# A change to a kernel

A Trainium2 kernel in raw Bass. Each change is traced through the code before it is run; then its result is given, and at the end why.

## The inputs

From the reference program:

~~~python
kernel_name = 'mk_gnn_preln_d2_gnn_r8_868b84'
~~~

The reference program's inputs, by name, type and shape:

~~~text
x: float32 [10000, 64]
src: int32 [160000]
dst: int32 [160000]
edge_attr_64: float32 [160000, 64]
L0_gnn_encW: float32 [64, 64]
L0_gnn_encb: float32 [64]
L0_gnn_eencW: float32 [64, 64]
L0_gnn_eencb: float32 [64]
L0_gnn_convW1: float32 [4, 64, 128]
L0_gnn_convb1: float32 [4, 128]
L0_gnn_convLnG: float32 [4, 128]
L0_gnn_convLnB: float32 [4, 128]
L0_gnn_convW2: float32 [4, 128, 64]
L0_gnn_convb2: float32 [4, 64]
L0_gnn_t: float32 [4]
L0_gnn_normG: float32 [4, 64]
L0_gnn_normB: float32 [4, 64]
L0_gnn_linW: float32 [64, 64]
L0_gnn_linb: float32 [64]
L1_gnn_WQ: float32 [64, 64]
L1_gnn_bQ: float32 [64]
L1_gnn_WK: float32 [64, 64]
L1_gnn_bK: float32 [64]
L1_gnn_WE: float32 [64, 64]
L1_gnn_bE: float32 [64]
L1_gnn_WV: float32 [64, 64]
L1_gnn_bV: float32 [64]
~~~

## The kernel

This version passes the check below. Parts that the changes do not touch are left out, as marked.

~~~python
from contextlib import ExitStack
import concourse.bass as bass
from concourse import mybir
N, E, D = 10000, 160000, 64
L, H = 4, 8
P = 128
EP = E // P
T = 25
NCH = EP // T
NPAIR = NCH // 2
NP = 125
NJ = N // NP
G = 8
NG = NJ // G
NGP = NG // 2
W = T + 1
WM = T + 2
HB = 128
HR = -(-N // HB)
BIG = 1.0e30
EPS, LN_EPS = 1e-7, 1e-5
C = 2
GATH = 16 * T
NGATH = 16 * G
INV_SQRT_HD = (D // H) ** -0.5
F32, I32, BF16 = mybir.dt.float32, mybir.dt.int32, mybir.dt.bfloat16
ALU, ACT, AX = mybir.AluOpType, mybir.ActivationFunctionType, mybir.AxisListType
def gnn_kernel(nc, a, out):
    ctx = ExitStack()
    with ctx:
        def sb(name, shape, dt=F32):
            return ctx.enter_context(nc.sbuf_tensor(name, shape, dt))
        def sem(name):
            return ctx.enter_context(nc.semaphore(name))
        def dram(name, shape, dt=F32):
            return nc.dram_tensor(name, shape, dt, kind="Internal").ap()
        def flat(t):
            return t[:, :, :].rearrange("p a b -> p (a b)")
        def groups(t, c):
            return t.rearrange("p (g c) -> p g c", c=c)
        xtab = dram("xtab", (N, D))
        kvtab = dram("kvtab", (N, 2 * D))
        qtab = dram("qtab", (N, D))
# ... lines 44 to 57 stand in the diff
        linw = sb("linw", [D + 1, D])
        kvqw = sb("kvqw", [D + 1, 3 * D])
        w1 = sb("w1", [D + 1, L * 2 * D])
        w1m = sb("w1m", [D + 1, L])
        w2 = sb("w2", [2 * D, L * D])
        b2 = sb("b2", [NP, L * D])
        w2m = sb("w2m", [2 * D, L])
        b2m = sb("b2m", [NP, L])
# ... lines 66 to 71 left out
        attr = [sb(f"attr{s}", [D + 1, T * P]) for s in range(2)]
        idx = [sb(f"idx{s}", [P, T], I32) for s in range(2)]
        kvg = [sb(f"kvg{s}", [P, T, 2 * D]) for s in range(2)]
        rows = [sb(f"rows{s}", [P, T, 2 * D]) for s in range(2)]
        zbuf = sb("zbuf", [P, D, T])
        mbuf = [sb(f"mbuf{s}", [P, D, T]) for s in range(2)]
        lbuf = sb("lbuf", [P, D, WM])
        flagx = sb("flagx", [P, D, WM])
        smax = sb("smax", [P, D, WM])
        wbuf = sb("wbuf", [P, D, T])
        ebuf = sb("ebuf", [P, D, W])
        fbuf = sb("fbuf", [P, D, W])
        mebuf = sb("mebuf", [P, D, W])
        dscan = sb("dscan", [P, D, W])
        nscan = sb("nscan", [P, D, W])
# ... lines 87 to 103 left out
        headnd = sb("headnd", [P, 2 * D])
        rcar = sb("rcar", [P, D])
        ab = sb("ab", [P, 2, D])
# ... lines 107 to 113 stand in the diff
        kvq = [groups(flat(rows[s])[0:NP, 2 * G * D:5 * G * D], 3 * D) for s in range(2)]
        recd = groups(flat(zbuf)[0:NP, 0:G * D], D)
        h0 = groups(flat(zbuf)[0:NP, G * D:2 * G * D], D)
        h0T = sb("h0T", [D + 1, G * P])
        sqb = groups(flat(mbuf[0])[0:NP, 0:2 * G * D], 2 * D)
        hn = groups(flat(mbuf[1])[0:NP, 0:2 * G * D], 2 * D)
        hrT = flat(wbuf)[:, 0:G * P]
        lnx = groups(flat(dscan)[0:NP, 0:G * D], D)
# ... lines 122 to 124 left out
        PS = ctx.enter_context(nc.psum_tensor("PS", [P, 4096], F32))
        ea = [PS[:, s * 2048:s * 2048 + T * D].rearrange("p (t c) -> p t c", c=D) for s in range(2)]
        psT = PS[0:D, 0:G * P].rearrange("p (g c) -> p g c", c=P)
        psH = PS[0:NP, 1024:2048].rearrange("p (g c) -> p g c", c=2 * D)
        psN = PS[:, 2048:3072].rearrange("p (g c) -> p g c", c=P)
        psX = PS[0:NP, 3072:3072 + G * D].rearrange("p (g c) -> p g c", c=D)
# ... lines 131 to 163 stand in the diff
        x_v = a["x"].rearrange("(p j) c -> p j c", p=NP)
        out_v = out.rearrange("(p j) c -> p j c", p=NP)
        xtab_v = xtab.rearrange("(p j) c -> p j c", p=NP)
        kvtab_v = kvtab.rearrange("(p j) c -> p j c", p=NP)
        qtab_v = qtab.rearrange("(p j) c -> p j c", p=NP)
        nd_v = ndrows[0:E, :].rearrange("(p e) c -> p e c", p=P)
        ms_v = msrows[0:E, :].rearrange("(p e) c -> p e c", p=P)
# ... lines 171 to 181 stand in the diff
        stored = [sem(f"stored{s}") for s in range(2)]
        ea_done, z_done, m_done, l_done, flag_done = (sem(n) for n in "ea_done z_done m_done l_done flag_done".split())
        s_done, w_done, hadd_done, hred_done, hmax_done, cs_done = (
            sem(n) for n in "s_done w_done hadd_done hred_done hmax_done cs_done".split())
        er_done, fr_done, e_done, f_done = (sem(n) for n in "er_done fr_done e_done f_done".split())
        me_done, d_done, n_done, cd_done, cn_done, rows_done = (
            sem(n) for n in "me_done d_done n_done cd_done cn_done rows_done".split())
# ... lines 189 to 195 stand in the diff
        rec_done, agg_done, h0_done, h0T_done, h0c_done, hw1_done, sq_done, ss_done, std_done, rstd_done = (
            sem(n) for n in "rec_done agg_done h0_done h0T_done h0c_done hw1_done sq_done ss_done std_done rstd_done".split())
        hn_done, hnT_done, hr_done, hw2_done, xadd_done = (
            sem(n) for n in "hn_done hnT_done hr_done hw2_done xadd_done".split())
        sq2_done, ss2_done, std2_done, rstd2_done, aff_done, xnew_done = (
            sem(n) for n in "sq2_done ss2_done std2_done rstd2_done aff_done xnew_done".split())
        p_ln, p_std, p_h, p_hT, p_hc, p_x, p_new = (
            sem(n) for n in "p_ln p_std p_h p_hT p_hc p_x p_new".split())
# ... lines 204 to 210 stand in the diff
            sem(n) for n in "q_hT q_hc q_lin q_x1 q_ln q_std q_h q_h2T q_h2c q_kvq q_kc".split())
        qs_in = [sem(f"qs_in{s}") for s in range(2)]
        ms_out = [sem(f"ms_out{s}") for s in range(2)]
        keep_done, qv_done, qsc_done, qc_done, kq_done, sr_done, c1_done, c2_done, ex_done, msg_done, ssc_done, sc_done, ro_done = (
            sem(n) for n in ("keep_done qv_done qsc_done qc_done kq_done sr_done c1_done c2_done ex_done msg_done "
# ... lines 216 to 222 stand in the diff
        LNK = 7
        BRK = 13
        NW = 20
        block = ctx.enter_context(nc.Block())
        held = {e: sem(f"held_{e}") for e in ("sp", "pool", "act", "pe", "dve")}
        def hold(eng, name):
# ... lines 229 to 236 stand in the diff
                (encw[0:D, :], a["encW"]), (encw[D:D + 1, :], a["encb"].unsqueeze(0)),
                (linw[0:D, :], a["linW"]), (linw[D:D + 1, :], a["linb"].unsqueeze(0)),
                (kvqw[0:D, 0:D], a["WK"]), (kvqw[D:D + 1, 0:D], a["bK"].unsqueeze(0)),
                (kvqw[0:D, D:2 * D], a["WV"]), (kvqw[D:D + 1, D:2 * D], a["bV"].unsqueeze(0)),
                (kvqw[0:D, 2 * D:3 * D], a["WQ"]), (kvqw[D:D + 1, 2 * D:3 * D], a["bQ"].unsqueeze(0)),
# ... lines 242 to 247 left out
            assert len(loads) == NW
            for dst, src in loads:
                sp.dma_start(dst, src).then_inc(w_in, 16)
            sp.dma_start(tcol[:, :], a["t"].partition_broadcast(P)).then_inc(w_in, 16)
# ... lines 252 to 287 stand in the diff
                sp.dma_start(xtab_v[:, bass.ds((j * 2 + s) * G, G), :], xnew[s]).then_inc(xnew_out[s], 16)
            with sp.Fori(0, L) as layer:
                with sp.Fori(0, NPAIR) as i:
# ... lines 291 to 318 stand in the diff
                load_x(q, q)
# ... lines 320 to 329 stand in the diff
            with sp.Fori(0, NPAIR) as i:
                for s in range(2):
                    c = sp.snap(i * 2 + s)
                    load_chunk(c, sp.snap(c + L * NCH), sp.snap(i + L * NPAIR), s)
                    sp.wait_ge(qv_done, c + 1)
# ... lines 335 to 354 stand in the diff
        def _(pool):
            pool.sem_inc(q_free, C)
            pool.memset(ident[:, :], 0.0).then_inc(pool_pro, 1)
            pool.memset(tri[:, :], 1.0).then_inc(pool_pro, 1)
            pool.iota(iota_i, pattern=[[1, HB]], base=0, channel_multiplier=0).then_inc(pool_pro, 1)
# ... lines 360 to 367 left out
            with pool.Fori(0, L) as layer:
# ... lines 369 to 382 left out
                pool.indirect_dma_start(headnd[:, :], None, ndrows,
                                        bass.IndirectOffsetOnAxis(ap=hidx[:, :], axis=0)).then_inc(head_in, 16)
                pool.wait_ge(br_dve, layer * BRK + BRK)
                hold(pool, "pool")
                pool.indirect_dma_start(ndrows, bass.IndirectOffsetOnAxis(ap=hidx[:, :], axis=0),
# ... lines 388 to 415 stand in the diff
            pool.indirect_dma_start(qhead[:, :], None, qtab,
                                    bass.IndirectOffsetOnAxis(ap=dsthead[:, :], axis=0)).then_inc(qhead_in, 16)
            with pool.Fori(0, NPAIR) as i:
                for s in range(2):
                    pool.wait_ge(idx_in[s], i * 16 + (16 + 16 * L * NPAIR))
# ... lines 421 to 425 left out
            for s in range(2):
                pool.wait_ge(ms_out[s], 16 * (NPAIR + 1))
            pool.indirect_dma_start(headnd[:, 0:D], None, msrows,
                                    bass.IndirectOffsetOnAxis(ap=hidx[:, :], axis=0)).then_inc(mhead_in, 16)
            pool.wait_ge(b_dve, 3)
# ... lines 431 to 444 stand in the diff
                act.sem_inc(x, C)
# ... lines 446 to 456 stand in the diff
                               start_f[:, bass.ds(c * T + 1, T)].unsqueeze(1).to_broadcast([P, D, T]),
                               ACT.Copy, scale=-BIG).then_inc(flag_done, 1)
                act.wait_ge(m_done, g + 1 + C)
# ... lines 460 to 471 left out
            def store_rows(c, g, u, s):
                act.wait_ge(n_done, g + 1 + C)
                act.wait_ge(stored[s], u * 16 + 16)
                act.activation(rows[s][:, :, 0:D].rearrange("p t c -> p c t"), nscan[:, :, 1:W], ACT.Copy)
                act.activation(rows[s][:, :, D:2 * D].rearrange("p t c -> p c t"), dscan[:, :, 1:W], ACT.Copy).then_inc(rows_done, 1)
                act.wait_ge(rows_done, g + 1 + C)
                act.dma_start(nd_v[:, bass.ds(c * T, T), :], rows[s][:, :, :]).then_inc(stored[s], 16)
            with act.Fori(0, L) as layer:
                g0 = act.snap(layer * NCH)
                u0 = act.snap(layer * NPAIR)
# ... lines 482 to 484 left out
                with act.Fori(0, NPAIR - 1) as i:
                    for s in range(2):
                        c = act.snap(i * 2 + s)
                        g = act.snap(g0 + c)
# ... lines 489 to 496 stand in the diff
                act.wait_ge(br_dve, layer * BRK + 4)
                act.activation(g12[:, :, :], g12[:, :, :], ACT.Exp).then_inc(br_act, 1)
                act.wait_ge(br_dve, layer * BRK + 10)
# ... lines 500 to 508 left out
                def normed():
                    for k in range(G):
                        ins = act.activation(hn[:, k, :], psH[:, k, :], ACT.Copy, scale=rstd[:, k:k + 1])
# ... lines 512 to 584 left out
            with act.Fori(0, NPAIR) as i:
                for s in range(2):
# ... lines 587 to 597 left out
                    act.activation(msout[s].rearrange("p t c -> p c t"), nscan[:, :, 1:W], ACT.Copy).then_inc(ro_done, 1)
                    act.wait_ge(ro_done, c + 1 + C)
                    act.dma_start(ms_v[:, bass.ds(c * T, T), :], msout[s]).then_inc(ms_out[s], 16)
# ... lines 601 to 607 stand in the diff
                    ins = pe.transpose(out[:, k, 0:NP], rows_[:, k, :], ident[0:NP, 0:NP])
                ins.then_inc(last, 1)
            pe.wait_ge(pool_pro, 6)
            pe.wait_ge(w_in, 16 * (NW + 5))
            with pe.Fori(0, NG) as q:
# ... lines 613 to 645 stand in the diff
                pe.transpose(psB, rows[1][:, T - 1, :], ident[:, :]).then_inc(br_pe, 1)
                pe.wait_ge(br_dve, layer * BRK + 6)
                pe.transpose(psA2, rsc[:, 0:P], ident[:, :])
# ... lines 649 to 652 left out
                def times_w1(q):
                    pe.wait_ge(h0c_done, q + 1)
                    for k in range(G):
                        ins = pe.matmul(psH[:, k, :], h0T[:, k * P:k * P + NP], w1[:, bass.ds(layer * (2 * D), 2 * D)], start=True, stop=True)
# ... lines 657 to 660 left out
                def times_w2(q):
# ... lines 662 to 664 left out
                    for k in range(G):
                        ins = pe.matmul(psX[:, k, :], hrT[:, k * P:k * P + NP], w2[:, bass.ds(layer * D, D)], start=True, stop=True)
# ... lines 667 to 687 left out
            def times_lin(q):
# ... lines 689 to 691 left out
                for k in range(G):
                    ins = pe.matmul(psX[:, k, :], h0T[:, k * P:k * P + NP], linw[:, :], start=True, stop=True)
# ... lines 694 to 697 left out
            def times_kvq(q):
# ... lines 699 to 701 left out
                for k in range(G):
                    ins = pe.matmul(psK[:, k, 0:3 * D], hrT[0:D + 1, k * P:k * P + NP], kvqw[:, :], start=True, stop=True)
# ... lines 704 to 725 left out
            pe.wait_ge(ro_done, NCH + C)
            pe.transpose(psA[0:D, :], msout[1][:, T - 1, :], ident[:, :]).then_inc(b_pe, 1)
            pe.wait_ge(b_dve, 1)
            pe.transpose(psB2[:, 0:D], xsc[0:D, 0:P], ident[0:D, 0:D]).then_inc(b_pe, 1)
# ... lines 730 to 736 stand in the diff
                v.sem_inc(o_out[s], 16)
                v.sem_inc(p_out[s], 16)
            chain = sem("dve_chain")
            count = [0, 0]
            def link(ins):
                count[0] += 1
                ins.then_inc(chain, 1)
                v.wait_ge(chain, count[0])
            def signal(ins):
                count[1] += 1
                ins.then_inc(dve_pro, 1)
                v.wait_ge(dve_pro, count[1])
# ... lines 749 to 767 stand in the diff
                v.wait_ge(steps, q * LNK + 1)
                v.tensor_scalar(mu[:, :], mu[:, :], 1.0 / D, None, ALU.mult).then_inc(steps, 1)
                v.wait_ge(steps, q * LNK + 2)
                v.tensor_tensor(lnx, x, mu[:, :].unsqueeze(2).to_broadcast([NP, G, D]), ALU.subtract).then_inc(steps, 1)
                v.wait_ge(steps, q * LNK + 3)
                v.tensor_tensor(lnsq, lnx, lnx, ALU.mult).then_inc(steps, 1)
                v.wait_ge(steps, q * LNK + 4)
                v.tensor_reduce(ss2[:, :], lnsq, AX.X, ALU.add).then_inc(steps, 1)
                v.wait_ge(std_sem, q + 1)
                v.reciprocal(rstd2[:, :], std2[:, :]).then_inc(steps, 1)
                v.wait_ge(steps, q * LNK + 6)
# ... lines 779 to 794 stand in the diff
            link(v.tensor_copy(dst_f, dst_i))
            v.tensor_copy(dsthead[:, :], dst_i[:, 0:1])
            link(v.tensor_copy(col[0], dprev))
            v.tensor_tensor(start_f[:, 1:EP], dst_f[:, 1:EP], dst_f[:, 0:EP - 1], ALU.not_equal)
# ... lines 799 to 807 left out
            v.tensor_copy(hidx[:, :], col[3])
            link(v.tensor_scalar(col[4], col[2], 0.0, None, ALU.is_equal))
            link(v.tensor_tensor(col[5], col[4], cont[:, :], ALU.mult))
            signal(v.tensor_copy(wbc, col[5].to_broadcast([P, P])))
# ... lines 812 to 855 stand in the diff
                v.wait_ge(cs_done, g + C)
                v.tensor_tensor(zbuf[:, :, :], ea[s].rearrange("p t c -> p c t"), xg[s].rearrange("p t c -> p c t"),
                                ALU.add).then_inc(z_done, 1)
# ... lines 859 to 875 left out
            def sums(g, s):
                v.wait_ge(f_done, g + 1 + C)
                v.wait_ge(cn_done, g + C)
                v.tensor_tensor(mebuf[:, :, 1:W], mbuf[s][:, :, :], ebuf[:, :, 1:W], ALU.mult).then_inc(me_done, 1)
                v.wait_ge(rows_done, g + C)
                v.tensor_tensor_scan(flat(dscan), flat(fbuf), flat(ebuf), 0.0, ALU.mult, ALU.add).then_inc(d_done, 1)
                v.wait_ge(me_done, g + 1 + C)
                v.tensor_tensor_scan(flat(nscan), flat(fbuf), flat(mebuf), 0.0, ALU.mult, ALU.add).then_inc(n_done, 1)
                v.wait_ge(d_done, g + 1 + C)
                v.tensor_copy(ebuf[:, :, 0], dscan[:, :, T]).then_inc(cd_done, 1)
                v.wait_ge(n_done, g + 1 + C)
                v.tensor_copy(mebuf[:, :, 0], nscan[:, :, T]).then_inc(cn_done, 1)
            with v.Fori(0, L) as layer:
                g0 = v.snap(layer * NCH)
                u0 = v.snap(layer * NPAIR)
                v.memset(lbuf[:, :, 0:1], -BIG)
                v.memset(ebuf[:, :, 0:1], 0.0)
# ... lines 893 to 900 stand in the diff
                    for s in range(2):
# ... lines 902 to 911 stand in the diff
                def bridge(ins):
                    step[0] += 1
                    ins.then_inc(br_dve, 1)
# ... lines 915 to 1068 left out
def kernel(x, src, dst, edge_attr_64, **w):
# ... lines 1070 to 1073 left out
    ins = {"x": x, "src": src, "dst": dst,
# ... lines 1075 to 1077 left out
        ins[n] = w["L0_gnn_" + n]
    for n in ("WQ", "bQ", "WK", "bK", "WE", "bE", "WV", "bV"):
        ins[n] = w["L1_gnn_" + n]
# ... lines 1081 to 1090 left out
~~~

## The check

Each version is built for the chip and then run in the instruction-level simulator with its race detector on. The run must end, and the outputs must be finite and agree with the reference within bounds. A version can fail by a data race, a semaphore race, a deadlock, NaN or inf, wrong values, a read of memory that it has not written, or a refusal by the build. The simulator fills memory that was never written with NaN and refuses most reads of bytes that still belong to an earlier tile.

## Change 1, to the kernel above

~~~diff
--- before.py
+++ after.py
@@ -44,14 +44,17 @@
         qstart = dram("qstart", (E, D))
         ndrows = dram("ndrows", (E + 1, 2 * D))
         msrows = dram("msrows", (E + 1, D))
-        endtab = dram("endtab", (NP, NJ), I32)
-        starttab = dram("starttab", (NP, NJ), I32)
         cnttab = dram("cnttab", (HR, HB))
         ident = sb("ident", [P, P])
         tri = sb("tri", [P, P])
         start_f = sb("start_f", [P, EP + 1])
         headneg = sb("headneg", [P, EP])
-        x_res = sb("x_res", [NP, NJ * D])
+        x_all = sb("x_all", [P, NJ * D])
+        x_res = x_all[0:NP, :]
+        endix = sb("endix", [NP, NJ], I32)
+        startix = sb("startix", [NP, NJ], I32)
+        counts = sb("counts", [HR, HB])
+        zeros = sb("zeros", [P, T * D // 4])
         eew = sb("eew", [D + 1, D])
         wew = sb("wew", [D + 1, D])
         encw = sb("encw", [D + 1, D])
@@ -107,7 +110,6 @@
         fixed = sb("fixed", [P, 2 * D])
         qhead = sb("qhead", [P, D])
         dsthead = sb("dsthead", [P, 1], I32)
-        nidx = [sb(f"nidx{s}", [NP, G], I32) for s in range(2)]
         nd = [kvg[s][0:NP, 0:G, :] for s in range(2)]
         xold = [groups(flat(rows[s])[0:NP, 0:G * D], D) for s in range(2)]
         xnew = [groups(flat(rows[s])[0:NP, G * D:2 * G * D], D) for s in range(2)]
@@ -131,33 +133,27 @@
         psK = PS[0:NP, 1024:1024 + G * 256].rearrange("p (g c) -> p g c", c=256)
         psA, psB = PS[:, 3712:3840], PS[:, 3840:3968]
         psA2, psB2 = PS[:, 1664:1792], PS[:, 1792:1920]
-        psHist = PS[0:HR, 3584:3584 + HB]
-        psOff = PS[0:NP, 3712:3713]
-        dst_i = flat(kvg[0])[:, 0:EP].bitcast(I32)
-        dst_f = flat(kvg[0])[:, EP:2 * EP]
-        ne_f = flat(kvg[1])[:, 0:EP]
-        tmp_i = flat(kvg[1])[:, EP:2 * EP].bitcast(I32)
-        hi_b = flat(rows[0])[:, 2560:2560 + EP // 2].bitcast(BF16)
-        lo_b = flat(rows[1])[:, 2560:2560 + EP // 2].bitcast(BF16)
+        psHist, psOff = PS[0:HR, 1664:1792], PS[0:NP, 1792:1793]
+        dst_i = flat(wbuf)[:, 0:EP].bitcast(I32)
+        dst_f = flat(mbuf[0])[:, 0:EP]
+        ne_f = flat(mbuf[1])[:, 0:EP]
+        tmp_i = flat(nscan)[:, 0:EP].bitcast(I32)
         iota_i = flat(smax)[:, 0:HB].bitcast(I32)
-        iota_b = flat(smax)[:, HB:HB + HB // 2].bitcast(BF16)
-        zero_b = flat(smax)[:, 2 * HB:2 * HB + HB // 2].bitcast(BF16)
-        pcol_i = flat(smax)[:, 3 * HB:3 * HB + 1].bitcast(I32)
-        col = [flat(smax)[:, 3 * HB + 1 + n:3 * HB + 2 + n] for n in range(8)]
-        dprev = flat(smax)[:, 3 * HB + 16:3 * HB + 17].bitcast(I32)
-        wbc = flat(smax)[:, 4 * HB:5 * HB]
-        oh_lo = [flat(b)[:, 0:T * HB // 2].bitcast(BF16).rearrange("p (t c) -> p t c", c=HB) for b in (ebuf, fbuf)]
-        oh_hi = [flat(b)[:, 0:T * HR // 2 + 1].bitcast(BF16)[:, 0:T * HR].rearrange("p (t c) -> p t c", c=HR)
-                 for b in (nscan, lbuf)]
-        cntbuf = flat(dscan)[0:HR, 0:HB]
-        cnt = flat(smax)[0:NP, 5 * HB:5 * HB + NJ]
-        cum = flat(smax)[0:NP, 6 * HB:6 * HB + NJ]
-        has = flat(smax)[0:NP, 7 * HB:7 * HB + NJ]
-        epos = flat(smax)[0:NP, 8 * HB:8 * HB + NJ]
-        epos_i = flat(smax)[0:NP, 9 * HB:9 * HB + NJ].bitcast(I32)
-        spos = flat(smax)[0:NP, 10 * HB:10 * HB + NJ]
-        spos_i = flat(smax)[0:NP, 11 * HB:11 * HB + NJ].bitcast(I32)
-        nrow = flat(smax)[0:1, 12 * HB:12 * HB + 2 * D]
+        pcol_i = flat(smax)[:, HB:HB + 1].bitcast(I32)
+        dprev = flat(smax)[:, HB + 1:HB + 2].bitcast(I32)
+        col = [flat(smax)[:, HB + 2 + n:HB + 3 + n] for n in range(6)]
+        wbc = flat(smax)[:, 2 * HB:3 * HB]
+        nrow = flat(smax)[0:1, 3 * HB:3 * HB + 2 * D]
+        used = [0]
+        def part(floats):
+            used[0] += floats
+            return x_all[:, used[0] - floats:used[0]]
+        oh_lo = part(T * HB // 2).bitcast(BF16).rearrange("p (t c) -> p t c", c=HB)
+        oh_hi = part(-(-T * HR // 2)).bitcast(BF16)[:, 0:T * HR].rearrange("p (t c) -> p t c", c=HR)
+        hi_b, lo_b = part(EP // 2).bitcast(BF16), part(EP // 2).bitcast(BF16)
+        iota_b = part(HB // 2).bitcast(BF16)
+        cnt, cum, has, epos, spos = (part(NJ)[0:NP, :] for n in range(5))
+        off = part(1)[0:NP, :]
         attrT = a["attrT"].rearrange("k (c m) -> k c m", c=NCH)
         src_v = a["src"].rearrange("(p e) -> p e", p=P)
         dst_v = a["dst"].rearrange("(p e) -> p e", p=P)
@@ -171,11 +167,12 @@
         qst_v = qstart.rearrange("(p e) c -> p (e c)", p=P)
         qst_t = qstart.rearrange("(p e) c -> p e c", p=P)
         cnt_v = cnttab.rearrange("a b -> (a b)")[0:N].rearrange("(p j) -> p j", p=NP)
-        x3 = x_res[:, :].rearrange("p (j c) -> p j c", c=D)
+        x3 = x_res.rearrange("p (j c) -> p j c", c=D)
         w_in, x_in, dst_in = sem("w_in"), sem("x_in"), sem("dst_in")
-        pool_pro, dve_pro, act_pro = sem("pool_pro"), sem("dve_pro"), sem("act_pro")
-        qzero, const_out, cnt_out, cnt_in, tab_out = (sem(n) for n in "qzero const_out cnt_out cnt_in tab_out".split())
-        dp_in, zero_done, onehots, hist, passT, offs = (sem(n) for n in "dp_in zero_done onehots hist passT offs".split())
+        pool_pro, dve_pro = sem("pool_pro"), sem("dve_pro")
+        qzero, const_out, cnt_out, cnt_in = (sem(n) for n in "qzero const_out cnt_out cnt_in".split())
+        dp_in, onehots, hist, counted, tables, passT, offs = (
+            sem(n) for n in "dp_in onehots hist counted tables passT offs".split())
         attr_in = [sem(f"attr_in{s}") for s in range(2)]
         idx_in = [sem(f"idx_in{s}") for s in range(2)]
         gathered = [sem(f"gathered{s}") for s in range(2)]
@@ -189,7 +186,6 @@
         reset_done, bias_done = sem("reset_done"), sem("bias_done")
         tail_done, br_pe, br_dve, br_act = (sem(n) for n in "tail_done br_pe br_dve br_act".split())
         head_in, head_out = sem("head_in"), sem("head_out")
-        nidx_in = [sem(f"nidx_in{s}") for s in range(2)]
         nd_in = [sem(f"nd_in{s}") for s in range(2)]
         xold_in = [sem(f"xold_in{s}") for s in range(2)]
         xnew_out = [sem(f"xnew_out{s}") for s in range(2)]
@@ -204,7 +200,6 @@
         p_out = [sem(f"p_out{s}") for s in range(2)]
         q_in = [sem(f"q_in{s}") for s in range(2)]
         q_free = sem("q_free")
-        q_idx = [sem(f"q_idx{s}") for s in range(2)]
         q_out = [sem(f"q_out{s}") for s in range(2)]
         q_sc = [sem(f"q_sc{s}") for s in range(2)]
         q_hT, q_hc, q_lin, q_x1, q_ln, q_std, q_h, q_h2T, q_h2c, q_kvq, q_kc = (
@@ -216,7 +211,6 @@
                              "ssc_done sc_done ro_done").split())
         qhead_in, a_reset = sem("qhead_in"), sem("a_reset")
         b_pe, b_dve, mhead_in, mhead_out = (sem(n) for n in "b_pe b_dve mhead_in mhead_out".split())
-        o_idx = [sem(f"o_idx{s}") for s in range(2)]
         o_in = [sem(f"o_in{s}") for s in range(2)]
         o_out = [sem(f"o_out{s}") for s in range(2)]
         o_done = sem("o_done")
@@ -229,8 +223,7 @@
             eng.sem_inc(held[name], 1)
         @block.sync
         def _(sp):
-            sp.dma_start(dst_i, dst_v).then_inc(dst_in, 16)
-            sp.dma_start(x_res[:, :], x_v.rearrange("p j c -> p (j c)")).then_inc(x_in, 16)
+            sp.dma_start(x_res, x_v.rearrange("p j c -> p (j c)")).then_inc(x_in, 16)
             loads = [
                 (eew[0:D, :], a["eencW"]), (eew[D:D + 1, :], a["eencb"].unsqueeze(0)),
                 (wew[0:D, :], a["WE"]), (wew[D:D + 1, :], a["bE"].unsqueeze(0)),
@@ -252,36 +245,25 @@
             for dst, src in ((ng, a["normG"]), (nb, a["normB"])):
                 sp.dma_start(dst[:, 0:(L - 1) * D], src[1:L, :].rearrange("l c -> (l c)").partition_broadcast(NP)).then_inc(w_in, 16)
                 sp.dma_start(dst[:, (L - 1) * D:], src[0, :].partition_broadcast(NP)).then_inc(w_in, 16)
+            sp.dma_start(dst_i, dst_v).then_inc(dst_in, 16)
             sp.wait_ge(dve_pro, 1)
             sp.dma_start(dprev[1:P, :], dst_v[0:P - 1, EP - 1:EP], allow_slow_non_contiguous=True).then_inc(dp_in, 16)
             sp.wait_ge(dve_pro, 2)
             sp.dma_start(ndrows[E:E + 1, :], nrow).then_inc(const_out, 16)
             sp.dma_start(msrows[E:E + 1, :], nrow[:, 0:D]).then_inc(const_out, 16)
+            with sp.Fori(0, NGP) as i:
+                for s in range(2):
+                    q = sp.snap(i * 2 + s)
+                    sp.wait_ge(p_new, q + 1 + C)
+                    sp.dma_start(xtab_v[:, bass.ds(q * G, G), :], xnew[s]).then_inc(p_out[s], 16)
             sp.wait_ge(dve_pro, 3)
-            with sp.Fori(0, NCH) as c:
-                sp.dma_start(qst_v[:, bass.ds(c * T * D, T * D)], flat(mebuf)[:, 0:T * D]).then_inc(qzero, 16)
-            with sp.Fori(0, NGP) as i:
-                for s in range(2):
-                    q = sp.snap(i * 2 + s)
-                    sp.wait_ge(p_new, q + 1)
-                    sp.dma_start(xtab_v[:, bass.ds(q * G, G), :], xnew[s]).then_inc(p_out[s], 16)
-            sp.wait_ge(dve_pro, 5)
-            sp.dma_start(cnttab, cntbuf).then_inc(cnt_out, 16)
-            sp.wait_ge(cnt_out, 16)
-            sp.dma_start(cnt, cnt_v).then_inc(cnt_in, 16)
-            sp.wait_ge(dve_pro, 7)
-            sp.dma_start(endtab, epos_i).then_inc(tab_out, 16)
-            sp.dma_start(starttab, spos_i).then_inc(tab_out, 16)
-            sp.wait_ge(tab_out, 32)
             def load_chunk(c, g, u, s):
                 sp.wait_ge(ea_done, g + 1)
                 sp.dma_start(attr[s][0:D, :], attrT[:, c, :]).then_inc(attr_in[s], 16)
                 sp.wait_ge(z_done, g + 1)
                 sp.dma_start(idx[s][:, :], src_v[:, bass.ds(c * T, T)]).then_inc(idx_in[s], 16)
             def load_group(layer, j, s):
-                u = sp.snap(layer * NGP + j)
-                sp.wait_ge(h0_done, u * 2 + s + 1)
-                sp.dma_start(nidx[s][:, :], endtab[:, bass.ds((j * 2 + s) * G, G)]).then_inc(nidx_in[s], 16)
+                sp.wait_ge(h0_done, layer * NG + (j * 2 + s + 1))
                 sp.dma_start(xold[s], xtab_v[:, bass.ds((j * 2 + s) * G, G), :]).then_inc(xold_in[s], 16)
             def store_group(layer, j, s):
                 sp.wait_ge(xnew_done, layer * NG + j * 2 + s + 1)
@@ -291,28 +273,29 @@
                     for s in range(2):
                         c = sp.snap(i * 2 + s)
                         load_chunk(c, sp.snap(layer * NCH + c), sp.snap(layer * NPAIR + i), s)
+                        with sp.If(layer < 1):
+                            sp.dma_start(qst_v[:, bass.ds(c * (T * D), T * D)].rearrange("p (n f) -> p n f", n=4),
+                                         zeros[:, :].unsqueeze(1).to_broadcast([P, 4, T * D // 4])).then_inc(qzero, 16)
+                with sp.If(layer < 1):
+                    sp.wait_ge(counted, NCH + C)
+                    sp.dma_start(cnttab, counts[:, :]).then_inc(cnt_out, 16)
+                    sp.wait_ge(cnt_out, 16)
+                    sp.dma_start(cnt, cnt_v).then_inc(cnt_in, 16)
                 for s in range(2):
                     sp.wait_ge(stored[s], layer * (16 * NPAIR) + 16 * (NPAIR + 1))
-                for j in range(3):
+                for j in range(4):
                     load_group(layer, j // 2, j % 2)
-                load_group(layer, 1, 1)
-                store_group(layer, 0, 0)
                 with sp.Fori(2, NGP) as j:
-                    load_group(layer, j, 0)
-                    store_group(layer, j - 2, 1)
-                    load_group(layer, j, 1)
-                    store_group(layer, j - 1, 0)
-                for j in range(NG - 3, NG):
+                    for s in range(2):
+                        load_group(layer, j, s)
+                        store_group(layer, j - 2, s)
+                for j in range(NG - 4, NG):
                     store_group(layer, j // 2, j % 2)
             def load_x(q, s):
                 sp.wait_ge(q_x1, q + 1)
                 hold(sp, "sp")
                 sp.dma_start(xold[s], xtab_v[:, bass.ds(q * G, G), :]).then_inc(q_in[s], 16)
                 sp.dma_start(xnew[s], x_v[:, bass.ds(q * G, G), :]).then_inc(q_in[s], 16)
-            def load_starts(q, s):
-                sp.wait_ge(q_free, q + 1)
-                hold(sp, "sp")
-                sp.dma_start(nidx[s][:, :], starttab[:, bass.ds(q * G, G)]).then_inc(q_idx[s], 16)
             for s in range(2):
                 sp.wait_ge(xnew_out[s], 16 * (L * NGP + 1))
             for q in range(2):
@@ -320,10 +303,7 @@
             with sp.Fori(0, NGP - 1) as i:
                 for s in range(2):
                     q = sp.snap(i * 2 + s)
-                    load_starts(q, s)
                     load_x(q + 2, s)
-            for q in (NG - 2, NG - 1):
-                load_starts(q, q % 2)
             for s in range(2):
                 sp.wait_ge(q_sc[s], NGP * NGATH)
                 sp.wait_ge(q_out[s], NGP * 32 + 32)
@@ -335,20 +315,10 @@
                     sp.dma_start(qs[s], qst_t[:, bass.ds(c * T, T), :]).then_inc(qs_in[s], 16)
             for s in range(2):
                 sp.wait_ge(ms_out[s], 16 * (NPAIR + 1))
-            def load_out(j, s):
-                sp.wait_ge(o_done, j * 2 + s + 1)
-                sp.dma_start(nidx[s][:, :], endtab[:, bass.ds((j * 2 + s) * G, G)]).then_inc(o_idx[s], 16)
-            def store_out(j, s):
-                sp.wait_ge(o_done, j * 2 + s + 1 + C)
-                sp.dma_start(out_v[:, bass.ds((j * 2 + s) * G, G), :], xnew[s]).then_inc(o_out[s], 16)
-            for s in range(2):
-                load_out(0, s)
-            with sp.Fori(0, NGP - 1) as j:
-                for s in range(2):
-                    store_out(j, s)
-                    load_out(j + 1, s)
-            for s in range(2):
-                store_out(NGP - 1, s)
+            with sp.Fori(0, NGP) as j:
+                for s in range(2):
+                    sp.wait_ge(o_done, j * 2 + s + 1 + C)
+                    sp.dma_start(out_v[:, bass.ds((j * 2 + s) * G, G), :], xnew[s]).then_inc(o_out[s], 16)
             for s in range(2):
                 sp.wait_ge(o_out[s], 16 * (NGP + 1))
         @block.gpsimd
@@ -388,28 +358,23 @@
                                         fixed[:, :], None).then_inc(head_out, 16)
                 pool.wait_ge(head_out, layer * 16 + 16)
                 hold(pool, "pool")
-                with pool.Fori(0, NGP) as j:
-                    for s in range(2):
-                        u = pool.snap(layer * NGP + j)
-                        pool.wait_ge(nidx_in[s], (u + 1) * 16)
-                        pool.wait_ge(h0_done, u * 2 + s + 1)
-                        hold(pool, "pool")
-                        for k in range(G):
-                            pool.indirect_dma_start(nd[s][:, k, :], None, ndrows,
-                                                    bass.IndirectOffsetOnAxis(ap=nidx[s][:, k:k + 1], axis=0)).then_inc(nd_in[s], 16)
+                for j in range(NG):
+                    pool.wait_ge(h0_done, layer * NG + (j + 1))
+                    hold(pool, "pool")
+                    for k in range(G):
+                        pool.indirect_dma_start(nd[j % 2][:, k, :], None, ndrows,
+                                                bass.IndirectOffsetOnAxis(ap=endix[:, j * G + k:j * G + k + 1], axis=0)).then_inc(nd_in[j % 2], 16)
                 for s in range(2):
                     pool.wait_ge(xnew_out[s], layer * (16 * NGP) + 16 * (NGP + 1))
             pool.wait_ge(qzero, 16 * NCH)
-            with pool.Fori(0, NGP) as i:
-                for s in range(2):
-                    pool.wait_ge(q_idx[s], i * 16 + 16)
-                    pool.wait_ge(q_kc, i * 2 + s + 1 + C)
-                    hold(pool, "pool")
-                    for k in range(G):
-                        pool.indirect_dma_start(qstart, bass.IndirectOffsetOnAxis(ap=nidx[s][:, k:k + 1], axis=0),
-                                                kvq[s][:, k, 2 * D:3 * D], None,
-                                                bounds_check=E - 1, oob_is_err=False).then_inc(q_sc[s], 16)
-                    pool.wait_ge(q_sc[s], i * NGATH + NGATH)
+            for j in range(NG):
+                pool.wait_ge(q_kc, j + 1 + C)
+                for k in range(G):
+                    pool.indirect_dma_start(qstart, bass.IndirectOffsetOnAxis(ap=startix[:, j * G + k:j * G + k + 1], axis=0),
+                                            kvq[j % 2][:, k, 2 * D:3 * D], None,
+                                            bounds_check=E - 1, oob_is_err=False).then_inc(q_sc[j % 2], 16)
+                if j:
+                    pool.wait_ge(q_sc[(j - 1) % 2], ((j - 1) // 2 + 1) * NGATH)
                     pool.sem_inc(q_free, 1)
             for s in range(2):
                 pool.wait_ge(q_out[s], NGP * 32 + 32)
@@ -431,14 +396,11 @@
             pool.indirect_dma_start(msrows, bass.IndirectOffsetOnAxis(ap=hidx[:, :], axis=0),
                                     fixed[:, 0:D], None).then_inc(mhead_out, 16)
             pool.wait_ge(mhead_out, 16)
-            with pool.Fori(0, NGP) as j:
-                for s in range(2):
-                    pool.wait_ge(o_idx[s], j * 16 + 16)
-                    pool.wait_ge(o_done, j * 2 + s + 1)
-                    hold(pool, "pool")
-                    for k in range(G):
-                        pool.indirect_dma_start(nd[s][:, k, 0:D], None, msrows,
-                                                bass.IndirectOffsetOnAxis(ap=nidx[s][:, k:k + 1], axis=0)).then_inc(o_in[s], 16)
+            for j in range(NG):
+                pool.wait_ge(o_done, j + 1)
+                for k in range(G):
+                    pool.indirect_dma_start(nd[j % 2][:, k, 0:D], None, msrows,
+                                            bass.IndirectOffsetOnAxis(ap=endix[:, j * G + k:j * G + k + 1], axis=0)).then_inc(o_in[j % 2], 16)
         @block.scalar
         def _(act):
             for x in (l_done, flag_done, er_done, fr_done, e_done, f_done, rows_done, qv_done, q_kc, ro_done):
@@ -446,11 +408,25 @@
             for s in range(2):
                 act.sem_inc(stored[s], 16)
                 act.sem_inc(ms_out[s], 16)
-            with act.Fori(0, NG) as q:
+            act.sem_inc(p_new, C)
+            def root(q):
                 act.wait_ge(p_ln, q * LNK + 5)
                 act.activation(std2[:, :], ss2[:, :], ACT.Sqrt, bias=epscol[0:NP, :], scale=1.0 / D).then_inc(p_std, 1)
-                act.wait_ge(p_hT, q + 1)
+            def encoded(q, u, s, following):
+                act.wait_ge(p_hT, q + 1 + C)
                 act.activation(h0T[0:D, :].rearrange("p (g c) -> p g c", c=P)[:, :, 0:NP], psT[:, :, 0:NP], ACT.Copy).then_inc(p_hc, 1)
+                if following:
+                    root(q + 1)
+                act.wait_ge(p_x, q + 1)
+                act.wait_ge(p_out[s], u * 16 + 16)
+                hold(act, "act")
+                act.activation(xnew[s], psX, ACT.Copy).then_inc(p_new, 1)
+            root(0)
+            with act.Fori(0, NGP - 1) as i:
+                for s in range(2):
+                    encoded(act.snap(i * 2 + s), i, s, True)
+            for s in range(2):
+                encoded(NG - 2 + s, NGP - 1, s, s == 0)
             def flags_and_logits(c, g, s, layer):
                 act.wait_ge(s_done, g + C)
                 act.activation(flagx[:, :, 1:T + 1],
@@ -489,8 +465,8 @@
                         flags_and_logits(c + 1, g + 1, 1 - s, layer)
                         store_rows(c, g, u0 + i, s)
                         exponentials(g + 1)
+                store_rows(NCH - 2, g0 + (NCH - 2), u0 + (NPAIR - 1), 0)
                 flags_and_logits(NCH - 1, g0 + (NCH - 1), 1, layer)
-                store_rows(NCH - 2, g0 + (NCH - 2), u0 + (NPAIR - 1), 0)
                 exponentials(g0 + (NCH - 1))
                 store_rows(NCH - 1, g0 + (NCH - 1), u0 + (NPAIR - 1), 1)
                 act.activation(tailr[:, :, :], smax[:, :, T].unsqueeze(1).to_broadcast([P, 2, D]), ACT.Copy).then_inc(tail_done, 1)
@@ -601,7 +577,7 @@
         @block.tensor
         def _(pe):
             pe.sem_inc(ea_done, C)
-            pe.sem_inc(hist, C)
+            pe.sem_inc(p_hT, C)
             def transposes(out, rows_, last):
                 hold(pe, "pe")
                 for k in range(G):
@@ -613,33 +589,34 @@
                 pe.wait_ge(p_h, q + 1)
                 transposes(psT, h0, p_hT)
                 pe.wait_ge(p_hc, q + 1)
+                pe.wait_ge(p_new, q + C)
+                hold(pe, "pe")
                 for k in range(G):
                     ins = pe.matmul(psX[:, k, :], h0T[:, k * P:k * P + NP], encw[:, :], start=True, stop=True)
                 ins.then_inc(p_x, 1)
             pe.wait_ge(dve_pro, 4)
             pe.matmul(psA, wbc, ident[:, :], start=True, stop=True).then_inc(passT, 1)
-            pe.wait_ge(zero_done, 1)
-            pe.matmul(psHist, zero_b[:, 0:HR], zero_b, start=True, stop=False)
-            with pe.Fori(0, NPAIR) as i:
-                for s in range(2):
-                    pe.wait_ge(onehots, i * 2 + s + 1 + C)
-                    for k in range(T):
-                        ins = pe.matmul(psHist, oh_hi[s][:, k, :], oh_lo[s][:, k, :], start=False, stop=False)
-                    ins.then_inc(hist, 1)
-            pe.matmul(psHist, zero_b[:, 0:HR], zero_b, start=False, stop=True).then_inc(hist, 1)
-            pe.wait_ge(dve_pro, 6)
-            pe.matmul(psOff, tri[0:NP, 0:NP], cum[:, NJ - 1:NJ], start=True, stop=True).then_inc(offs, 1)
             def edge_terms(g, u, s, weight):
                 pe.wait_ge(attr_in[s], u * 16 + 16)
                 pe.wait_ge(z_done, g + 1)
                 for k in range(T):
                     ins = pe.matmul(ea[s][:, k, :], attr[s][:, k * P:(k + 1) * P], weight[:, :], start=True, stop=True)
                 ins.then_inc(ea_done, 1)
-            pe.wait_ge(dve_pro, 8)
             with pe.Fori(0, L) as layer:
                 with pe.Fori(0, NPAIR) as i:
                     for s in range(2):
+                        with pe.If(layer < 1):
+                            c = pe.snap(i * 2 + s)
+                            pe.wait_ge(onehots, c + 1)
+                            pe.wait_ge(counted, c + C)
+                            hold(pe, "pe")
+                            for k in range(T):
+                                ins = pe.matmul(psHist, oh_hi[:, k, :], oh_lo[:, k, :], start=k == 0, stop=k == T - 1)
+                            ins.then_inc(hist, 1)
                         edge_terms(pe.snap(layer * NCH + i * 2 + s), pe.snap(layer * NPAIR + i), s, eew)
+                with pe.If(layer < 1):
+                    pe.wait_ge(tables, 1)
+                    pe.matmul(psOff, tri[0:NP, 0:NP], cum[:, NJ - 1:NJ], start=True, stop=True).then_inc(offs, 1)
                 pe.wait_ge(tail_done, layer + 1)
                 pe.wait_ge(cn_done, layer * NCH + NCH + C)
                 pe.transpose(psA, tailr[:, :, :].rearrange("p a c -> p (a c)"), ident[:, :])
@@ -730,7 +707,7 @@
         @block.vector
         def _(v):
             for x in (z_done, m_done, s_done, w_done, cs_done, me_done, d_done, n_done, cd_done, cn_done,
-                      h0_done, xadd_done, q_x1, onehots, msg_done, qsc_done, ssc_done, o_done):
+                      h0_done, xadd_done, q_x1, counted, msg_done, qsc_done, ssc_done, o_done):
                 v.sem_inc(x, C)
             for s in range(2):
                 v.sem_inc(xnew_out[s], 16)
@@ -749,19 +726,10 @@
             signal(v.memset(dprev, -1))
             v.memset(nrow[:, 0:D], 0.0)
             signal(v.memset(nrow[:, D:2 * D], 1.0))
-            signal(v.memset(mebuf[:, :, :], 0.0))
-            for s in range(2):
-                v.memset(attr[s][D:D + 1, :], 1.0)
-            v.memset(h0T[:, :], 1.0)
+            v.memset(h0T[D:D + 1, :], 1.0)
             v.memset(rsc[:, 0:1], -BIG)
             v.memset(xsc[:, 0:1], 0.0)
             link(v.memset(epscol[:, :], LN_EPS))
-            v.wait_ge(w_in, 16 * (NW + 5))
-            for weight, mean, k, n in ((w1, w1m, D + 1, 2 * D), (w2, w2m, 2 * D, D), (b2, b2m, NP, D)):
-                wv = weight[:, :].rearrange("k (l n) -> k l n", l=L)
-                link(v.tensor_reduce(mean[:, :], wv, AX.X, ALU.add))
-                link(v.tensor_scalar(mean[:, :], mean[:, :], 1.0 / n, None, ALU.mult))
-                link(v.tensor_tensor(wv, wv, mean[:, :].unsqueeze(2).to_broadcast([k, L, n]), ALU.subtract))
             def layer_norm(x, q, steps, std_sem):
                 hold(v, "dve")
                 v.tensor_reduce(mu[:, :], x, AX.X, ALU.add).then_inc(steps, 1)
@@ -779,16 +747,15 @@
                 v.tensor_tensor(lnx, lnx, rstd2[:, :].unsqueeze(2).to_broadcast([NP, G, D]), ALU.mult).then_inc(steps, 1)
                 v.wait_ge(steps, q * LNK + 7)
             v.wait_ge(x_in, 16)
-            with v.Fori(0, NGP) as i:
-                for s in range(2):
-                    q = v.snap(i * 2 + s)
-                    layer_norm(x3[:, bass.ds(q * G, G), :], q, p_ln, p_std)
-                    v.tensor_scalar(h0, lnx, 0.0, None, ALU.max).then_inc(p_h, 1)
-                    v.wait_ge(p_x, q + 1)
-                    v.wait_ge(p_out[s], i * 16 + 16)
-                    v.tensor_copy(xnew[s], psX).then_inc(p_new, 1)
-                    v.wait_ge(p_new, q + 1)
-            link(v.memset(x_res[:, :], 0.0))
+            with v.Fori(0, NG) as q:
+                layer_norm(x3[:, bass.ds(q * G, G), :], q, p_ln, p_std)
+                v.wait_ge(p_hT, q + C)
+                v.tensor_scalar(h0, lnx, 0.0, None, ALU.max).then_inc(p_h, 1)
+                v.wait_ge(p_h, q + 1)
+            for s in range(2):
+                v.memset(attr[s][D:D + 1, :], 1.0)
+            v.memset(counts[:, :], 0.0)
+            signal(v.memset(zeros[:, :], 0.0))
             v.wait_ge(dst_in, 16)
             v.wait_ge(dp_in, 16)
             v.wait_ge(pool_pro, 6)
@@ -812,44 +779,56 @@
             v.wait_ge(passT, 1)
             link(v.tensor_copy(passkeep[:, :], psA))
             link(v.tensor_scalar(passneg[:, :], passkeep[:, :], -1.0, BIG, ALU.add, ALU.mult))
-            v.memset(zero_b, 0.0).then_inc(zero_done, 1)
             v.tensor_copy(iota_b, iota_i)
             link(v.tensor_scalar(tmp_i, dst_i, 7, None, ALU.logical_shift_right))
             link(v.tensor_copy(hi_b, tmp_i))
             link(v.tensor_scalar(tmp_i, dst_i, HB - 1, None, ALU.bitwise_and))
             link(v.tensor_copy(lo_b, tmp_i))
-            with v.Fori(0, NPAIR) as i:
-                for s in range(2):
-                    c = v.snap(i * 2 + s)
-                    v.wait_ge(hist, c + 1)
-                    v.tensor_tensor(oh_hi[s], hi_b[:, bass.ds(c * T, T)].unsqueeze(2).to_broadcast([P, T, HR]),
-                                    iota_b[:, 0:HR].unsqueeze(1).to_broadcast([P, T, HR]), ALU.is_equal)
-                    v.tensor_tensor(oh_lo[s], lo_b[:, bass.ds(c * T, T)].unsqueeze(2).to_broadcast([P, T, HB]),
-                                    iota_b.unsqueeze(1).to_broadcast([P, T, HB]), ALU.is_equal).then_inc(onehots, 1)
-            v.wait_ge(hist, NCH + 1 + C)
-            signal(v.tensor_copy(cntbuf, psHist))
-            v.wait_ge(cnt_in, 16)
-            link(v.tensor_tensor_scan(cum, cnt, cnt, 0.0, ALU.add, ALU.max))
-            signal(v.tensor_scalar(has, cnt, 0.0, None, ALU.is_gt))
-            v.wait_ge(offs, 1)
-            link(v.tensor_copy(col[6][0:NP, :], psOff))
-            link(v.tensor_scalar(cum, cum, col[6][0:NP, :], None, ALU.add))
-            link(v.tensor_tensor(spos, cum, cnt, ALU.subtract))
-            for pos, before in ((epos, 1.0), (spos, 0.0)):
-                link(v.tensor_scalar(pos, cum if before else spos, -before - E, None, ALU.add))
-                link(v.tensor_tensor(pos, pos, has, ALU.mult))
-                link(v.tensor_scalar(pos, pos, float(E), None, ALU.add))
-            link(v.tensor_copy(epos_i, epos))
-            signal(v.tensor_copy(spos_i, spos))
+            def one_hots(c):
+                v.tensor_tensor(oh_hi, hi_b[:, bass.ds(c * T, T)].unsqueeze(2).to_broadcast([P, T, HR]),
+                                iota_b[:, 0:HR].unsqueeze(1).to_broadcast([P, T, HR]), ALU.is_equal)
+                v.tensor_tensor(oh_lo, lo_b[:, bass.ds(c * T, T)].unsqueeze(2).to_broadcast([P, T, HB]),
+                                iota_b.unsqueeze(1).to_broadcast([P, T, HB]), ALU.is_equal).then_inc(onehots, 1)
+            def add_counts(c):
+                v.wait_ge(counted, c + C)
+                v.wait_ge(hist, c + 1)
+                v.tensor_tensor(counts[:, :], counts[:, :], psHist, ALU.add).then_inc(counted, 1)
+            for c in range(2):
+                one_hots(c)
+                add_counts(c)
+            v.wait_ge(w_in, 16 * (NW + 5))
+            for weight, mean, k, n in ((w1, w1m, D + 1, 2 * D), (w2, w2m, 2 * D, D), (b2, b2m, NP, D)):
+                wv = weight[:, :].rearrange("k (l n) -> k l n", l=L)
+                link(v.tensor_reduce(mean[:, :], wv, AX.X, ALU.add))
+                link(v.tensor_scalar(mean[:, :], mean[:, :], 1.0 / n, None, ALU.mult))
+                link(v.tensor_tensor(wv, wv, mean[:, :].unsqueeze(2).to_broadcast([k, L, n]), ALU.subtract))
             v.wait_ge(const_out, 32)
-            v.wait_ge(tab_out, 32)
-            v.wait_ge(qzero, 16 * NCH)
             for s in range(2):
                 v.wait_ge(p_out[s], 16 * (NGP + 1))
             v.memset(lbuf[:, :, T + 1:WM], -BIG)
             v.memset(flagx[:, :, 0:1], 0.0)
             v.memset(flagx[:, :, T + 1:WM], -BIG)
-            signal(v.memset(fbuf[:, :, 0:1], 0.0))
+            link(v.memset(fbuf[:, :, 0:1], 0.0))
+            def node_tables():
+                steps = [0]
+                def table(ins):
+                    steps[0] += 1
+                    ins.then_inc(tables, 1)
+                    v.wait_ge(tables, steps[0])
+                v.wait_ge(cnt_in, 16)
+                table(v.tensor_tensor_scan(cum, cnt, cnt, 0.0, ALU.add, ALU.max))
+                v.tensor_scalar(has, cnt, 0.0, None, ALU.is_gt)
+                v.wait_ge(offs, 1)
+                table(v.tensor_copy(off, psOff))
+                table(v.tensor_scalar(cum, cum, off, None, ALU.add))
+                table(v.tensor_tensor(spos, cum, cnt, ALU.subtract))
+                for pos, before in ((epos, 1.0), (spos, 0.0)):
+                    table(v.tensor_scalar(pos, cum if before else spos, -before - E, None, ALU.add))
+                    table(v.tensor_tensor(pos, pos, has, ALU.mult))
+                    table(v.tensor_scalar(pos, pos, float(E), None, ALU.add))
+                v.tensor_copy(endix[:, :], epos)
+                table(v.tensor_copy(startix[:, :], spos))
+                table(v.memset(x_res, 0.0))
             def message(c, g, u, s):
                 v.wait_ge(gathered[s], u * GATH + GATH)
                 v.wait_ge(ea_done, g + 1 + C)
@@ -893,8 +872,6 @@
                 v.memset(mebuf[:, :, 0:1], 0.0)
                 v.memset(headr[:, :], -BIG).then_inc(reset_done, 1)
                 v.wait_ge(reset_done, layer + 1)
-                v.tensor_tensor(x3, x3, b2[:, bass.ds(layer * D, D)].unsqueeze(1).to_broadcast([NP, NJ, D]), ALU.add).then_inc(bias_done, 1)
-                v.wait_ge(bias_done, layer + 1)
                 message(0, g0, u0, 0)
                 maximum(0, g0, 0)
                 with v.Fori(0, NPAIR - 1) as i:
@@ -902,10 +879,17 @@
                         c = v.snap(i * 2 + s)
                         g = v.snap(g0 + c)
                         message(c + 1, g + 1, u0 + i + s, 1 - s)
+                        with v.If(layer < 1):
+                            one_hots(c + 2)
                         sums(g, s)
                         maximum(c + 1, g + 1, 1 - s)
+                        with v.If(layer < 1):
+                            add_counts(c + 2)
+                with v.If(layer < 1):
+                    node_tables()
+                v.tensor_tensor(x3, x3, b2[:, bass.ds(layer * D, D)].unsqueeze(1).to_broadcast([NP, NJ, D]), ALU.add).then_inc(bias_done, 1)
+                sums(g0 + (NCH - 2), 0)
                 message(NCH - 1, g0 + (NCH - 1), u0 + (NPAIR - 1), 1)
-                sums(g0 + (NCH - 2), 0)
                 maximum(NCH - 1, g0 + (NCH - 1), 1)
                 sums(g0 + (NCH - 1), 1)
                 step = [0]
~~~

### Trace

1. Hunks in order.
- DRAM `endtab`, `starttab` go; SBUF `endix`, `startix`, `counts`, `zeros`, `x_all` arrive; `x_res` becomes `x_all[0:NP]`.
- `nidx` and semaphores `nidx_in`, `q_idx`, `o_idx`, `tab_out`, `zero_done`, `act_pro` go; `counted`, `tables` arrive.
- `psHist`, `psOff` move to PS columns 1664:1792 and 1792; `dst_i`, `dst_f`, `ne_f`, `tmp_i` move to `wbuf`, `mbuf[0]`, `mbuf[1]`, `nscan`; single `oh_lo`, `oh_hi` and the tables move into `x_all`.
- SP: `dst_i` load later; `qstart` zeroing and the counts round trip move into layer 0; group loads and stores reordered.
- Pool: unrolled loops index `endix`, `startix`; `q_free` lags one group.
- ACT: takes the `psX` to `xnew` copy; tail `store_rows` moves earlier.
- PE: per-chunk histogram inside layer 0; `pe.wait_ge(dve_pro, 8)` removed.
- DVE: `one_hots`, `add_counts`, `node_tables`; bias add moves; tail `sums` moves earlier; `h0T` memset covers row D only.

2. Carving of `x_all` (5120 floats): 1600 + 988 + 625 + 625 + 64 + 400 + 1 = 4303, inside the tensor. HR = 79, so `oh_hi` holds 1976 bf16 for 1975 used. New SBUF is 320 + 320 + 512 + 1600 bytes less 64; the total cannot be formed, as allocations are left out.

3. Does the carving overwrite `x_res` while it is read? The last `layer_norm` reads `x3` in its subtract, followed by `v.wait_ge(steps, q * LNK + 3)`; `iota_b` and `hi_b` are written later. `table(v.memset(x_res, 0.0))` follows `v.wait_ge(offs, 1)` and `add_counts(49)`, so PE has finished `cum` and `oh_*`. The bias add comes after that memset's wait.

4. Prologue pipeline. `p_hT` and `p_new` start at 2. DVE q=0 waits `p_hT >= 2`, q=9 waits 11, i.e. transposes of q=8 done before `h0` is rewritten. ACT `encoded(q)` waits `p_hT >= q+3`. PE matmul q waits `p_new >= q+2`: copy q-1 of `psX` done. Transposes q+1 into `psT` follow PE's `wait_ge(p_hc, q+1)`. `root(q+1)` needs `p_ln >= 7(q+1)+5`, which DVE reaches once past `p_h >= q+1`, needing nothing later from ACT; `std2` was read by reciprocal q before that count. `psT` banks 0-1 and `psX` bank 6 differ. No cycle forms.

5. `dve_pro`: 1 `dprev`, 2 `nrow`, 3 `zeros`, 4 `wbc`. SP waits 3 before the layer loop, covering `zeros` and, in DVE completion order, the ones-row of `attr`. PE waits 4 for `psA`. `dst_i` in `wbuf` is loaded early; no printed prologue line touches `wbuf`.

6. PSUM banks, 512 floats each. `ea[0]` spans 0:1600 (banks 0-3), `ea[1]` 2048:3648 (banks 4-7). `psHist` 1664:1792 and `psOff` 1792 lie in bank 3 (1536:2048), sharing it with `ea[0][:, 24, :]` at 1536:1600. The Trainium skill, "PSUM — Partial Sum Buffer", states that two engines on one bank and quadrant at once collide even at disjoint columns. `psHist` covers partitions 0-78, `ea[0]` all 128.

7. Is bank 3 shared in time, chunk 0? PE: wait `onehots >= 1`, `counted >= 2` (initial), 25 matmuls into `psHist`, `hist` becomes 1. Next is `edge_terms(0, 0, 0)`: `attr_in[0] >= 16`, `z_done >= 1` (initial 2, met). It writes `ea[0]`, with k=24 in bank 3. DVE `add_counts(0)` waits `counted >= 2`, `hist >= 1`, then reads `psHist`. PE has no wait on `counted >= 3` before `edge_terms(0)`; that wait comes only at c=1. DVE has no wait on `ea_done` in `add_counts`. The DVE read of bank 3 and PE's write of `ea[0][:, 24, :]` have no ordering either way. The bytes are disjoint; the bank and quadrants are the same.

8. Timing of that pair. DVE reads 128 columns right after `hist` fires, while PE needs 24 matmuls before reaching bank 3, so real overlap is unlikely; the lack of an edge holds on every schedule.

9. Middle trip, c'=4 (hist chunk), s=0. DVE trip c=2: `message(3)`, `one_hots(4)`, `sums(2)`, `maximum(3)`, `add_counts(4)`. PE: `hist(4)`, then `edge_terms(4)` waits `z_done >= 5`, met by `message(2)`. The same unordered pair recurs at every even chunk. For odd chunks: `hist(3)` writes bank 3 after `onehots >= 4`; `one_hots(3)` follows `message(2)` on DVE, whose add read `ea[0]`, so that completes first in DVE order. `message(4)` follows `add_counts(4)` and waits `ea_done >= 7`, leaving it clear. `ea[1]` never touches bank 3.

10. Accumulation flags. `start=k == 0` clears bank 3's written bits; `ea` matmuls use `start=True, stop=True` and do not interleave with the 25 histogram matmuls, so each group is whole. Values are right if no collision occurs.

11. Single-buffered one-hots. `one_hots(c+1)` follows `add_counts(c)`, which waited `hist >= c+1`, so PE finished reading. `hist(c+1)` waits `counted >= c+3`, after the read of `psHist`. `counts` memset is followed by `signal`'s wait.

12. Deadlock check at the end of layer 0. The loop runs i=0..23, c=0..47, giving `add_counts` up to 49; `counted` reaches 52 = NCH + C. SP reaches that wait after `load_chunk(49)`, needing `ea_done >= 50` (edge 47 done) and `z_done >= 50` (`message(47)`; the loop does up to `message(48)`). PE `edge_terms(49)` waits `z_done >= 50`, met; then `tables >= 1`, given after `cnt_in`. `psOff` in bank 3 comes after `tables >= 1`, past `message(48)`. `tables` is used once, counts 1..13.

13. Tail order. Before, ACT ran `flags_and_logits(49)` then `store_rows(48)`; now `store_rows(48)` waits `n_done >= 51`, from `sums(48)`, moved ahead of `message(49)`. `sums(48)` needs `f_done >= 51` and `rows_done >= 50`, both from ACT's last loop trip. The two moves match.

14. SP groups: loads 0-3, then load j before store j-2 per slot. `load_group(2,0)` waits `h0_done >= 5`, h0 of group 2. Whether that needs the store of group 0 is decided in lines left out.

15. Removed waits. `endix` reaches Pool through `br_dve`, after `node_tables`. `v.wait_ge(qzero...)` guarded `mebuf`, no longer a source. `q_free` now gets 2 + 9 increments; its waiters are left out. `h0T` columns NP:P stay unwritten in rows 0:D, and printed matmuls read `k * P:k * P + NP` only. `zeros` broadcast as a DMA source repeats elements, which the Trainium skill, "DMA: Bandwidth & Descriptors", allows. `has` is read after several `table` waits.

16. Weighing. The one fault shown by printed lines is steps 6-7: DVE's read of `psHist` against PE's write of `ea[0][:, 24, :]` in bank 3, unordered from chunk 0. The old placement at 3584 finished the histogram before any `edge_terms`, behind `dve_pro >= 8`, now removed. Semaphore counts close and no deadlock appears. The forecast is a data race as a PSUM bank conflict, with a real chance of passing if only byte overlap is flagged.

Verdict before the run: it fails with a data race (chance of passing: 36 in 100).

### Result

The version failed with a data race.

~~~text
PsumBankConflict: PSUM bank conflict (core 0): PE WRITE(PS) and the earlier DVE READ(PS) both use PSUM bank 3, partitions 0-31, and nothing orders them: the earlier instruction is DVE instruction #118 and engine PE is only synchronized with DVE instructions through #117.
Prior Instruction I-3006 : DVE TensorTensor wait:S[hist]>=1 out=[dt.float32@counts_set:[[128, 79], [1, 128]]] in=[dt.float32@counts_set:[[128, 79], [1, 128]], dt.float32@PS_set+1664:[[4096, 79], [1, 128]]] op=AluOpType.add  update:S[counted]++1
Current Instruction I-2330 :  PE Matmult out=[dt.float32@PS_set+1536:[[4096, 128], [1, 64]]] in=[dt.float32@eew_set:[[64, 65], [1, 64]], dt.float32@attr0_set+3072:[[3200, 65], [1, 128]]] start_tensor_calc=True stop_tensor_calc=True tile_size=(128, 128) tile_position=(0, 0)  update:S[ea_done]++1
~~~

## Trying a fix

Steps 6 and 7 found this: the prior instruction is `add_counts(0)` reading `psHist` at 1664, the current one the k=24 matmul of `edge_terms(0)` at 1536. A repair must make PE wait for `counted` on even chunks; `ea` leaves no bank free for `psHist`.

~~~diff
--- before.py
+++ after.py
@@ -614,4 +614,6 @@
                                 ins = pe.matmul(psHist, oh_hi[:, k, :], oh_lo[:, k, :], start=k == 0, stop=k == T - 1)
                             ins.then_inc(hist, 1)
+                            if s == 0:
+                                pe.wait_ge(counted, c + 1 + C)
                         edge_terms(pe.snap(layer * NCH + i * 2 + s), pe.snap(layer * NPAIR + i), s, eew)
                 with pe.If(layer < 1):
~~~

PE now enters each even `edge_terms` of layer 0 only after the DVE read of `psHist`; odd chunks write `ea[1]`, clear of bank 3. The new risk is a deadlock, but `add_counts(c)` comes after `message(c - 1)`, which needs only `edge_terms(c - 1)`, already issued. The next increment of `counted` needs the next `hist`, so no semaphore race should arise. What remains is a second fault in the reordered group loads or the lagging `q_free`, whose partners are left out. Chance of passing: 80 in 100.

The patched version passed the check.

The pass confirms that the wait orders the `psHist` read before `ea[0]` is written; the patched version was not run on a chip. It cures the fault, though 24 of the 25 `ea` matmuls avoid bank 3 and wait too, losing overlap with `sums`, `maximum` and `add_counts`. "must make PE wait" is too strong: `add_counts` could wait on `ea_done`. "needs only `edge_terms(c - 1)`" is false: `message` also waits on `gathered` and `cs_done`.

## Why change 1 failed

The deciding rule comes from the Trainium skill, "PSUM — Partial Sum Buffer": two engines on one bank and quadrant at once collide even at disjoint columns. The check applies the rule to any two such accesses that nothing orders. Before the change `psHist` shared bank 7 with `ea[1]`, and `pe.wait_ge(dve_pro, 8)` held every `edge_terms` behind the read.

On a chip an overlap raises `PSUM_COLLISION` and can return wrong data to the reader; how often the two would overlap was not run.

The trace in hindsight. The forecast before the run was right, and steps 6, 7 and 9 decided it. Step 12 has one false count: `tables` "counts 1..13". `node_tables` calls `table` 12 times: the scan, the copy to `off`, the add to `cum`, the subtract into `spos`, three calls each for `epos` and `spos`, the copy to `startix` and the memset of `x_res`. PE waits only for 1, so the verdict does not turn on it. The result settles step 16's doubt: disjoint bytes in one bank are flagged. Steps 2, 14 and 15 rested on left-out lines; the patched version's pass shows no reported failure there.

To carry over. When a PSUM view is moved, or a phase that reads PSUM is folded into a loop of matmuls, divide each view's columns, counted in floats, by 512 to find shared banks. Then check that any two accesses to that bank by different engines, reads and writes alike, are ordered wherever they touch the same 32-partition quadrant, even where the columns are disjoint.
